# A change to a kernel

A Trainium2 kernel in raw Bass. Each change is traced through the code before it is run; then its result is given, and at the end why.

## The inputs

From the reference program:

~~~python
kernel_name = 'mk_decoder_postln_d2_seqx_r8_5b4922'
~~~

The reference program's inputs, by name, type and shape:

~~~text
x: float32 [8, 128, 256]
ctx_2048: float32 [8, 128, 256]
mask_BxSxS2_ff0: float32 [8, 128, 128]
L0_attn_Wq: float32 [256, 256]
L0_attn_bq: float32 [256]
L0_attn_Wk: float32 [256, 256]
L0_attn_bk: float32 [256]
L0_attn_Wv: float32 [256, 256]
L0_attn_bv: float32 [256]
L0_attn_Wo: float32 [256, 256]
L0_attn_bo: float32 [256]
L0_attn_alibi_slopes: float32 [16]
L0_xattn_ssm_kernel: float32 [16, 256]
L0_xattn_D: float32 [16]
L0_ffn_router_w: float32 [256, 8]
L0_ffn_router_b: float32 [8]
L0_ffn_expert_w: float32 [8, 256, 256]
L0_ffn_expert_b: float32 [8, 256]
L0_ffn_out_w: float32 [256, 256]
L0_ffn_out_b: float32 [256]
L1_attn_Wq: float32 [256, 256]
L1_attn_Wk: float32 [256, 256]
L1_attn_Wv: float32 [256, 256]
L1_attn_Wo: float32 [256, 256]
L1_attn_gamma: float32 [16]
L1_attn_beta: float32 [16]
L1_xattn_wq: float32 [256, 256]
L1_xattn_bq: float32 [256]
L1_xattn_wk: float32 [256, 256]
L1_xattn_bk: float32 [256]
L1_xattn_wv: float32 [256, 256]
L1_xattn_bv: float32 [256]
L1_xattn_wo: float32 [256, 256]
L1_xattn_bo: float32 [256]
L1_ffn_w_gate: float32 [1024, 256]
L1_ffn_w_up: float32 [1024, 256]
L1_ffn_w_down: float32 [256, 1024]
~~~

## The kernel

This version passes the check below. Parts that the changes do not touch are left out, as marked.

~~~python
from contextlib import ExitStack
import concourse.bass as bass
from concourse import mybir
F32 = mybir.dt.float32
BF16 = mybir.dt.bfloat16
ALU = mybir.AluOpType
ACT = mybir.ActivationFunctionType
AX = mybir.AxisListType
B, S, D = 8, 128, 256
H, HD = 16, 16
PAD = 32
LANES, GROUPS = 4, 4
KC = D // 128
MH, MD = 16, 8
E = 8
FF = 1024
FC = FF // 128
LN_EPS = 1e-5
Q_EPS = 1e-8
ACT_EPS = 1e-5
ROUND = 1.5 * 2.0 ** 23
A, MIX, MOE, LIN, CROSS, FFN = range(6)
ATT = {A: 0, LIN: 1, CROSS: 2}
STG = {A: 0, MOE: 1, LIN: 2}
SEMAPHORES = """
x_staged xt_ps xt qk_ps v_ps q_pad k_pad v qt_ps kt_ps qt kt scores scores_read exped probs
pv pv_sb sum_ps rec o_n ot_ps ot out_ps
ln_sum ln_stats ln_mv ln_var ln_rstd x xb den hold stored const_ready pads_ready
qk_c qk_sq qk_var qk_sd qk_rstd
kv y_ps y_q mixed mix_xt_ps mix_xt mix_out_ps toep_ready
moe_xt_ps moe_xt logits gate_logits gate_max gate_shift gate_exp gate_gt gate_eq gate_tie gate_sum
gate_rank gate_top gate_total gate_rec gates h_ps gelu moe_acc moe_ot_ps moe_ot moe_out_ps
bias_parts lin_prep lin_ready cross_prep cross_ready w_int w_int_ps w_scale_ps
x_amax x_scale x_rec x_clip x_add x_int o_amax o_scale o_rec o_clip o_add o_int
ctx_free q_scaled ctx_staged masked maxed  cross_exped pt_ps pt out_scaled
ffn_abs ffn_abs_ps ffn_mean ffn_inv ffn_fac ffn_low ffn_high ffn_ready ffn_xt_ps ffn_xt up_ps silu hid_f ht_ps ht had_ps had_sb gate_ps up_kept
fly1 fly2 z_amax z_scale z_prod z_rec z_prep z_clip z_add z_int zt_ps zt ffn_out_ps x_prep
""".split()
LOADS = "x x_rest const a a_small ctx toep moe moe_small moe_bias lin cross mask ffn0 ffn1 ffn2".split()
def loop(eng, visit, first):
    with eng.Fori(first // 2, B // 2) as t:
        visit(2 * t, 0)
        visit(2 * t + 1, 1)
OPEN, REST = "open", "rest"
def join(tail, last, head, first, after=None, opens=0):
    for k in range(max(last - B + 1, first)):
        if k < opens:
            head(k, k % 2, OPEN)
        if B + k <= last:
            tail(B + k, k % 2)
        if k < opens:
            head(k, k % 2, REST)
        elif k < first:
            head(k, k % 2)
        if after is not None:
            after(k)
def at(s, skew):
    e = s - skew
    return e if not isinstance(s, int) or 0 <= e < B else None
def half_of(n, j):
    return 2 * n - 1 + j
def past(e, first):
    return not isinstance(e, int) or e >= first
def build(nc, t_in, out):
    st = ExitStack()
    with st:
        def sb(name, shape, dt=F32):
            return st.enter_context(nc.sbuf_tensor(name, shape, dt))
        def psum(name, shape, dt=F32):
            return st.enter_context(nc.psum_tensor(name, shape, dt))
        x_res = sb("x_res", [128, B, D])
        ctx_t = sb("ctx_t", [128, KC, B, S])
        mask_sb = sb("mask_sb", [128, B, S])
        ident = sb("ident", [128, 128])
        ident_h = sb("ident_h", [128, 128], BF16)
        keep = sb("keep", [128, 128])
        had = sb("had", [128, 3, 128])
        pos = sb("pos", [128, 2])
        ones = sb("ones", [128, 128])
        neghalf = sb("neghalf", [128, 2 * H])
        euler = sb("euler", [128, E])
        lower = sb("lower", [128, E, E])
        a_wqk = sb("a_wqk", [128, KC, 2 * D])
        a_wv = sb("a_wv", [128, KC, D])
# ... lines 85 to 200 left out
        g2 = psum("g2", [128, 512])
        g3 = psum("g3", [128, 512])
        m = {n: st.enter_context(nc.semaphore(n)) for n in SEMAPHORES}
        load = {n: st.enter_context(nc.semaphore("load_" + n)) for n in LOADS}
        block = st.enter_context(nc.Block())
        def entry(t, b):
            return t[:, b, :] if isinstance(b, int) else t[:, bass.ds(b, 1), :]
        def heads(ap):
            return ap.rearrange("p (h d) -> p h d", d=HD)
        def half(ap):
            return ap.bitcast(BF16)
        @block.sync
        def _(sp):
            def get(dst, name, group):
                sp.dma_start(dst, t_in[name]).then_inc(load[group], 16)
# ... lines 216 to 258 left out
        def _(pe):
            def turn(dst, src, idm, n=KC):
                for c in range(n):
                    last = pe.transpose(dst[:, c * 128:(c + 1) * 128], src[:, c * 128:(c + 1) * 128], idm[:, :])
                return last
            def product(dst, lhs_t, w):
                n = w.shape[1]
                for c in range(n):
                    last = pe.matmul(dst, lhs_t[:, c * 128:(c + 1) * 128], w[:, c, :], start=(c == 0), stop=(c == n - 1))
                return last
            def attention(layer, base, stage_base):
                cross = layer == CROSS
                idm = ident_h if cross else ident
                def weighted_sum(v, vp, halves=(0, 1)):
                    w = probs_t if cross else probs[:, vp, :]
                    pe.wait_ge(m["v"], base + (min(v + 2, B) if isinstance(v, int) else v + 2))
                    for j in halves:
                        if cross:
                            pe.wait_ge(m["pt"], half_of(v + 1, j))
                        else:
                            pe.wait_ge(m["probs"], half_of(base + v + 1, j))
                        for g in range(GROUPS):
                            for i in (2 * j, 2 * j + 1):
                                last = pe.matmul(g2[32 * i:32 * i + 32, g * S:(g + 1) * S], v_aug[:, vp, LANES * g + i, :],
                                                 w[:, i * 512 + g * S:i * 512 + (g + 1) * S], start=True, stop=True)
                    if j == 1:
                        last.then_inc(m["pv"], 1)
                def project(f, p):
                    if cross:
                        pe.wait_ge(m["ctx_staged"], f + 1)
                        ctx = ctx_s[:, p, :, :].rearrange("p c s -> p (c s)")
                        product(g1[:, D:2 * D], ctx, c_wk[:, :, :])
                        pe.wait_ge(m["xt"], base + f + 1)
                        product(g1[:, 0:D], xi_t[:, p, :], c_wint[:, 0, :, :]).then_inc(m["qk_ps"], 1)
                    else:
                        pe.wait_ge(m["xt"], base + f + 1)
                        product(g1[:, :], x_t[:, p, :], (a_wqk if layer == A else l_wqk)[:, :, :]).then_inc(m["qk_ps"], 1)
                def project_values(f, p):
                    first = isinstance(f, int) and f == 0
                    if cross:
                        if first:
                            pe.wait_ge(m["pv_sb"], base)
                        ctx = ctx_s[:, p, :, :].rearrange("p c s -> p (c s)")
                        product(g2[:, 0:D], ctx, c_wv[:, :, :]).then_inc(m["v_ps"], 1)
                    else:
                        if layer == LIN and first:
                            pe.wait_ge(m["moe_ot"], B - 1)
                        product(g2[:, 0:D], x_t[:, p, :], (a_wv if layer == A else l_wv)[:, :, :]).then_inc(m["v_ps"], 1)
                def turn_sums(z, p):
                    if layer > A or past(z, 1):
                        pe.wait_ge(m["ln_sum"], layer * B + z)
                    pe.wait_ge(m["pv_sb"], base + z + 1)
                    turn(g3, o_sum[:, p, :], ident, GROUPS).then_inc(m["sum_ps"], 1)
                def turn_heads(z, p):
                    if cross:
                        pe.wait_ge(m["o_int"], z + 1)
                        turn(half(g3[:, 0:128]), oi[:, p, :], idm).then_inc(m["ot_ps"], 1)
                    else:
                        pe.wait_ge(m["o_n"], base + z + 1)
                        turn(g3, o_n[:, p, :], idm).then_inc(m["ot_ps"], 1)
                def output(z, p):
                    pe.wait_ge(m["ot"], base + z + 1)
                    if cross:
                        product(g3[:, D:2 * D], oi_t[:, p, :], c_wint[:, 1, :, :]).then_inc(m["out_ps"], 1)
                    else:
                        product(g3[:, D:2 * D], o_t[:, p, :], (a_wo if layer == A else l_wo)[:, :, :]).then_inc(m["out_ps"], 1)
                def turn_qk(f, p):
                    n = base + f + 1
                    pe.wait_ge(m["q_pad"], n)
                    turn(g0, q_pad[:, p, :, :].rearrange("p h d -> p (h d)"), ident, GROUPS).then_inc(m["qt_ps"], 1)
                    pe.wait_ge(m["k_pad"], n)
                    turn(g1, k_pad[:, p, :, :].rearrange("p h d -> p (h d)"), ident, GROUPS).then_inc(m["kt_ps"], 1)
                def score(f, v, p):
                    n = base + f + 1
                    pe.wait_ge(m["qt"], n)
                    pe.wait_ge(m["kt"], n)
                    rows = HD + 2 if layer == A else HD
                    for j in range(2):
                        if cross and v is not None:
                            pe.wait_ge(m["pt"], half_of(v + 1, j))
                        elif cross:
                            pe.wait_ge(m["scores_read"], 4 * B)
                        elif past(f, 1):
                            pe.wait_ge(m["scores_read"], half_of(n - 1, j))
                        elif layer == LIN:
                            pe.wait_ge(m["gelu"], E // 2 * B)
                        for g in range(GROUPS):
# ... lines 346 to 351 left out
                def turn_weights(v, vp):
                    for j in range(2):
                        pe.wait_ge(m["cross_exped"], half_of(v + 1, j))
                        for i in (2 * j, 2 * j + 1):
                            last = turn(sc[:, i, :], probs[:, vp, i * 512:(i + 1) * 512], ident, GROUPS)
                        last.then_inc(m["pt_ps"], 1)
                def visit(s, p, part=None):
                    f, v, z = at(s, 0), at(s, 1), at(s, 2)
                    if f is not None and part != REST:
                        if cross:
                            pe.wait_ge(m["x_int"], f + 1)
                            turn(half(g0[:, 0:128]), xi[:, p, :], idm).then_inc(m["xt_ps"], 1)
                        else:
                            pe.wait_ge(m["x_staged"], stage_base + f + 1)
                            turn(g0, xs[:, p, :], idm).then_inc(m["xt_ps"], 1)
                    if z is not None:
                        turn_sums(z, p)
                    if f is not None and part != REST:
                        project(f, p)
                    if part == OPEN:
                        return
                    if layer == A and z is not None:
                        turn_heads(z, p)
                    if f is not None:
                        project_values(f, p)
                    if layer == LIN and z is not None:
                        turn_heads(z, p)
                    if layer == LIN and v is not None:
                        weighted_sum(v, 1 - p, (0,))
                    if z is not None and not cross:
                        output(z, p)
                    if cross and f is None and z is not None:
                        turn_heads(z, p)
                        output(z, p)
                    if f is not None:
                        turn_qk(f, p)
                    if layer == LIN and v is not None:
                        weighted_sum(v, 1 - p, (1,))
                    if layer == A and v is not None:
                        weighted_sum(v, 1 - p)
                    if cross and v is not None:
                        turn_weights(v, 1 - p)
                    if cross and f is not None and z is not None:
                        turn_heads(z, p)
                        output(z, p)
                    if f is not None:
                        score(f, v, p)
                    if cross and v is not None:
                        weighted_sum(v, 1 - p)
                return visit
            pe.wait_ge(load["const"], 48)
            pe.wait_ge(load["a"], 48)
            visit_a = attention(A, 0, 0)
            join(None, 0, visit_a, 2)
            loop(pe, visit_a, 2)
            def cross_weights():
# ... lines 408 to 420 left out
            def convolve(h):
                pe.wait_ge(m["kv"], KC * (h + 1))
                if h >= 2:
                    pe.wait_ge(m["y_q"], KC * (h - 1))
                r = h % 2
                pe.matmul(sc[:, 2 * r, :], toep[:, h, 0:128], kv[:, r, 0, :], start=True, stop=True).then_inc(m["y_ps"], 1)
                pe.matmul(sc[:, 2 * r + 1, :], toep[:, h, 128:256], kv[:, r, 0, :], start=True, stop=False)
                pe.matmul(sc[:, 2 * r + 1, :], toep[:, h, 0:128], kv[:, r, 1, :], start=False, stop=True).then_inc(m["y_ps"], 1)
            pe.wait_ge(m["toep_ready"], 2)
            pe.wait_ge(m["scores_read"], 2 * B)
            for b in range(B):
                if b == B - 1:
                    convolve(0)
                pe.wait_ge(m["x"], b + 1)
                if b >= 2:
                    pe.wait_ge(m["mix_xt"], b - 1)
                turn((g0, g1)[b % 2], x_res[:, b, :], ident).then_inc(m["mix_xt_ps"], 1)
            convolve(1)
            pe.wait_ge(m["mix_xt"], B)
            cross_weights()
            for h in range(2, MH):
                convolve(h)
            pe.wait_ge(m["mixed"], KC * MH)
            for b in range(B):
                if b >= 2:
                    pe.wait_ge(m["ln_sum"], MIX * B + b - 1)
                for c in range(KC):
                    last = pe.transpose((g2, g3)[b % 2][:, c * 128:(c + 1) * 128], o_all[:, c, b, :], ident[:, :])
                last.then_inc(m["mix_out_ps"], 1)
            def visit_moe(s, p):
                f, z = at(s, 0), at(s, 2)
                if f is not None:
                    pe.wait_ge(m["x_staged"], STG[MOE] * B + f + 1)
                    turn(g0, xs[:, p, :], ident).then_inc(m["moe_xt_ps"], 1)
                if z is not None:
                    pe.wait_ge(m["moe_acc"], E * z + E)
                    if isinstance(z, int) and z == B - 1:
                        pe.wait_ge(m["v"], B + 1)
                    turn(g2, o_n[:, p, :], ident).then_inc(m["moe_ot_ps"], 1)
                if f is not None:
                    pe.wait_ge(m["moe_xt"], f + 1)
                    product(g1[:, 0:E], x_t[:, p, :], router_w[:, :, :]).then_inc(m["logits"], 1)
                    for q in range(E // 2):
                        if past(f, 1):
                            pe.wait_ge(m["gelu"], 4 * f - 3 + q)
                        cols = slice(2 * q * D, 2 * (q + 1) * D)
                        pe.matmul(sc[:, q, :], row_sel_h[:, q, :], moe_b3[:, :], start=True, stop=False)
                        for c in range(KC):
                            last = pe.matmul(sc[:, q, :], x_t[:, p, c * S:(c + 1) * S], moe_w[:, c, cols],
                                             start=False, stop=(c == KC - 1))
                        last.then_inc(m["h_ps"], 1)
                        if q == 0 and z is not None:
                            moe_out(z, p)
                else:
                    moe_out(z, p)
            def moe_out(z, p):
                if past(z, 1):
                    pe.wait_ge(m["ln_sum"], MOE * B + z)
                pe.wait_ge(m["moe_ot"], z + 1)
                product(g3[:, 0:D], o_t[:, p, :], out_w[:, :, :]).then_inc(m["moe_out_ps"], 1)
            pe.wait_ge(m["bias_parts"], 6)
            pe.wait_ge(m["cross_ready"], 2)
            pe.wait_ge(load["moe"], 32)
            pe.wait_ge(load["moe_small"], 64)
            join(None, 0, visit_moe, 2)
            loop(pe, visit_moe, 2)
            pe.wait_ge(m["lin_ready"], 1)
            pe.wait_ge(load["lin"], 80)
            visit_lin = attention(LIN, B, STG[LIN] * B)
            def ternary_mean(k, first):
                pe.wait_ge(m["ffn_abs"], k + 1)
                for i in range(first, k + 1):
                    last = pe.matmul(g0[:, i:i + 1], ones[:, :], f_abs[:, i:i + 1], start=True, stop=True)
                last.then_inc(m["ffn_abs_ps"], 1)
                pe.wait_ge(m["ffn_mean"], 1 if k == 1 else 2)
            def after(k):
                if k == 1:
                    ternary_mean(1, 0)
            join(visit_moe, B + 1, visit_lin, 2, after, 2)
            loop(pe, visit_lin, 2)
            visit_cross = attention(CROSS, 2 * B, 0)
            def after(k):
                if k == 1:
                    ternary_mean(2, 2)
            join(visit_lin, B + 1, visit_cross, 2, after, 2)
            loop(pe, visit_cross, 2)
            def rotated(v, p, j):
                if isinstance(v, int) and v == 0 and j == 1:
                    pe.wait_ge(m["ln_sum"], FFN * B)
                if past(v, 1):
                    pe.wait_ge(m["had_sb"], half_of(v, j))
                for q in range(2):
                    dst = (g2, g3)[j][:, q * 256:(q + 1) * 256]
                    lo, hi = (f_ht[:, p, c * 128:(c + 1) * 128] for c in (2 * j + q, 2 * j + q + 4))
                    pe.matmul(dst, lo, had[:, 0:2, :], start=True, stop=False)
                    last = pe.matmul(dst, hi, had[:, 1:3, :], start=False, stop=True)
                last.then_inc(m["had_ps"], 1)
            def visit_ffn(s, p):
                f, v, z = at(s, 0), at(s, 1), at(s, 2)
                if v is not None:
                    pe.wait_ge(m["hid_f"], v + 1)
                    if z is not None and past(z, 1):
                        pe.wait_ge(m["ln_sum"], FFN * B + z)
                    for j in range(2):
                        turn((g0, g1)[j], f_h[:, 1 - p, j * 512:(j + 1) * 512], ident, FC // 2).then_inc(m["ht_ps"], 1)
                    pe.wait_ge(m["ht"], half_of(v + 1, 0))
                if f is not None:
                    pe.wait_ge(m["x_int"], B + f + 1)
                    turn(half(g0[:, 0:128]), xi[:, p, :], ident_h).then_inc(m["ffn_xt_ps"], 1)
                if v is not None:
                    pe.wait_ge(m["ht"], half_of(v + 1, 1))
                    rotated(v, 1 - p, 0)
                if f is not None:
                    pe.wait_ge(m["ffn_xt"], f + 1)
                    if past(f, 1):
                        pe.wait_ge(m["hid_f"], f)
# ... lines 537 to 547 left out
                if z is not None:
# ... lines 549 to 551 left out
                    product(g0[:, D:2 * D], f_zt[:, p, :], f_down[:, :, :]).then_inc(m["ffn_out_ps"], 1)
            def after(k):
                if k == 0:
                    pe.wait_ge(load["mask"], 32)
            join(visit_cross, B + 1, visit_ffn, 2, after)
            loop(pe, visit_ffn, 2)
            join(visit_ffn, B + 1, None, 0)
        @block.scalar
        def _(act):
            def attention(layer, base):
                def banks(j):
                    return sc[:, 2 * j:2 * j + 2, :].rearrange("p i n -> p (i n)")
                def weights(p, j):
                    return probs[:, p, j * 1024:(j + 1) * 1024]
                def summed(v, vp):
                    act.wait_ge(m["pv"], base + v + 1)
                    act.activation(o_sum[:, vp, :], g2[:, :], ACT.Copy).then_inc(m["pv_sb"], 1)
                def turned(n, p):
                    act.wait_ge(m["qt_ps"], n)
                    act.activation(q_t[:, p, :], g0[:, :], ACT.Copy).then_inc(m["qt"], 1)
                    act.wait_ge(m["kt_ps"], n)
                    act.activation(k_t[:, p, :], g1[:, :], ACT.Copy).then_inc(m["kt"], 1)
                def visit(s, p, part=None):
                    f, v = at(s, 0), at(s, 1)
                    n = base + f + 1 if f is not None else None
                    if layer == CROSS:
                        if f is not None and part != REST:
                            act.wait_ge(m["xt_ps"], n)
                            act.activation(xi_t[:, p, :], half(g0[:, 0:128]), ACT.Copy).then_inc(m["xt"], 1)
                        if part == OPEN:
                            return
                        if v is not None:
                            for j in range(2):
                                act.wait_ge(m["maxed"], half_of(v + 1, j))
                                for h in range(j * H // 2, (j + 1) * H // 2):
                                    w = probs[:, 1 - p, h * S:(h + 1) * S]
                                    last = act.activation(w, w, ACT.Exp, bias=mx[:, 1 - p, h:h + 1])
                                last.then_inc(m["cross_exped"], 1)
                        if f is not None:
                            turned(n, p)
                        if v is not None:
                            for j in range(2):
                                act.wait_ge(m["pt_ps"], half_of(v + 1, j))
                                act.activation(probs_t[:, j * 1024:(j + 1) * 1024], banks(j), ACT.Copy).then_inc(m["pt"], 1)
                        if v is not None:
                            summed(v, 1 - p)
                        return
                    if layer == LIN and f is not None:
                        act.wait_ge(m["qk_c"], f + 1)
                        act.activation(qk_sq[:, p, :], qk_c[:, p, :], ACT.Square).then_inc(m["qk_sq"], 1)
                        act.wait_ge(m["qk_var"], f + 1)
                        act.activation(qk_sd[:, p, :], qk_var[:, p, :], ACT.Sqrt, scale=1.0 / HD, bias=eps_col[:, :])\
                           .then_inc(m["qk_sd"], 1)
                    if f is not None:
                        turned(n, p)
                    if v is not None:
                        summed(v, 1 - p)
                    if f is not None:
                        for j in range(2):
                            act.wait_ge(m["scores"], half_of(n, j))
                            if layer == A:
                                act.activation(weights(p, j), banks(j), ACT.Tanh, scale=1.0 / (30.0 * HD ** 0.5))\
                                   .then_inc(m["scores_read"], 1)
                                act.wait_ge(m["scores_read"], half_of(n, j))
                                act.activation(weights(p, j), weights(p, j), ACT.Exp, scale=30.0).then_inc(m["exped"], 1)
                            else:
                                act.activation(weights(p, j), banks(j), ACT.Square, scale=HD ** -0.5).then_inc(m["scores_read"], 1)
                return visit
            visit_a = attention(A, 0)
            join(None, 0, visit_a, 2)
            loop(act, visit_a, 2)
            join(visit_a, B, None, 0)
            for b in range(B):
                act.wait_ge(m["mix_xt_ps"], b + 1)
                act.activation(q_all[:, :, b, :], (g0, g1)[b % 2][:, 0:D].rearrange("p (c s) -> p c s", c=KC), ACT.Copy)\
                   .then_inc(m["mix_xt"], 1)
            act.wait_ge(m["w_int_ps"], 1)
            act.activation(c_wint[:, :, :, :].rearrange("p w c n -> p (w c n)"), half(g0[:, :]), ACT.Copy).then_inc(m["cross_ready"], 1)
            act.wait_ge(m["w_scale_ps"], 1)
            act.activation(c_swb[:, :, :].rearrange("p w n -> p (w n)"), g1[:, :], ACT.Copy).then_inc(m["cross_ready"], 1)
            def visit_moe(s, p):
                f = at(s, 0)
                if f is not None:
                    for q in range(E // 2):
                        act.wait_ge(m["h_ps"], 4 * f + q + 1)
                        act.activation(expert_h[:, p, q, :], sc[:, q, :], ACT.Gelu_apprx_tanh).then_inc(m["gelu"], 1)
            join(None, 0, visit_moe, 2)
            loop(act, visit_moe, 2)
            visit_lin = attention(LIN, B)
            join(None, 0, visit_lin, 2)
            loop(act, visit_lin, 2)
            visit_cross = attention(CROSS, 2 * B)
            join(visit_lin, B, visit_cross, 2, None, 2)
            loop(act, visit_cross, 2)
            def rotated(v, p, j):
                act.wait_ge(m["had_ps"], half_of(v + 1, j))
                act.activation(f_w[:, p, j * 512:(j + 1) * 512], (g2, g3)[j][:, :], ACT.Copy).then_inc(m["had_sb"], 1)
            def visit_ffn(s, p):
                f, v, z = at(s, 0), at(s, 1), at(s, 2)
                if v is not None:
                    for j in range(2):
                        act.wait_ge(m["ht_ps"], half_of(v + 1, j))
                        act.activation(f_ht[:, 1 - p, j * 512:(j + 1) * 512], (g0, g1)[j][:, :], ACT.Copy).then_inc(m["ht"], 1)
                if f is not None:
                    act.wait_ge(m["ffn_xt_ps"], f + 1)
                    act.activation(xi_t[:, p, :], half(g0[:, 0:128]), ACT.Copy).then_inc(m["ffn_xt"], 1)
                if v is not None:
                    rotated(v, 1 - p, 0)
                if f is not None:
                    act.wait_ge(m["gate_ps"], f + 1)
                    act.activation(f_silu[:, p, :], sc[:, 0:2, :].rearrange("p i n -> p (i n)"), ACT.Silu,
                                   scale=fs[:, p, 2:3]).then_inc(m["silu"], 1)
                if v is not None:
                    rotated(v, 1 - p, 1)
                if z is not None:
                    act.wait_ge(m["zt_ps"], z + 1)
                    act.activation(f_zt[:, p, :], half(g1[:, :]), ACT.Copy).then_inc(m["zt"], 1)
            join(visit_cross, B, visit_ffn, 2)
            loop(act, visit_ffn, 2)
            join(visit_ffn, B + 1, None, 0)
        @block.gpsimd
        def _(pool):
            pool.memset(ones[:, :], 1.0).then_inc(m["const_ready"], 1)
            pool.memset(neghalf[:, :], -0.5).then_inc(m["const_ready"], 1)
# ... lines 676 to 678 left out
            def power(dst, base, exponent, done):
                pool.tensor_tensor(dst, base, exponent, ALU.pow).then_inc(done, 1)
            def norms(layer, skew, bias=None):
                def visit(s, p, part=None):
                    if part == REST:
                        return
                    f, z = at(s, 0), at(s, skew)
                    zp = (p + skew) % 2
                    if layer == MOE and f is not None:
                        pool.wait_ge(m["gate_shift"], f + 1)
                        power(ge[:, p, :], euler[:, :], gs[:, p, :], m["gate_exp"])
                    if layer == CROSS and f is not None:
                        if past(f, 2):
                            pool.wait_ge(m["v_ps"], 2 * B + f - 1)
                            pool.sem_inc(m["ctx_free"], 1)
                        src = ctx_t[:, :, f, :] if isinstance(f, int) else ctx_t[:, :, bass.ds(f, 1), :]
                        pool.tensor_copy(ctx_s[:, p, :, :], src).then_inc(m["ctx_staged"], 1)
                    if z is not None:
                        if bias is not None:
                            pool.tensor_tensor(xb[:, zp, :], entry(x_res, z), bias, ALU.add).then_inc(m["xb"], 1)
                        n = layer * B + z + 1
                        pool.wait_ge(m["ln_var"], n)
                        power(rstd[:, zp:zp + 1], veps[:, zp:zp + 1], neghalf[:, 0:1], m["ln_rstd"])
                return visit
            def products(h):
                ch = slice(MD * h, MD * (h + 1))
                if h >= 2:
                    pool.wait_ge(m["y_ps"], 2 * (h - 1))
                for c in range(KC):
                    k = ctx_t[:, c, :, ch]
                    pool.tensor_tensor(kv[:, h % 2, c, :].rearrange("p (b i j) -> p b i j", b=B, i=MD),
                                       k.unsqueeze(3).to_broadcast([128, B, MD, MD]),
                                       k.unsqueeze(2).to_broadcast([128, B, MD, MD]), ALU.mult).then_inc(m["kv"], 1)
# ... lines 712 to 717 left out
            pool.tensor_tensor(toep[:, :, 0:128], toep[:, :, 0:128], direct, ALU.add).then_inc(m["toep_ready"], 1)
            pool.wait_ge(load["ctx"], 16)
            pool.wait_ge(m["bias_parts"], 6)
            products(0)
            products(1)
            pool.wait_ge(load["x"], 16)
            pool.wait_ge(load["x_rest"], 16)
            pool.wait_ge(load["a_small"], 32)
            visit_a = norms(A, 2, a_bias[:, 3, :])
            join(None, 0, visit_a, 2)
            loop(pool, visit_a, 2)
            join(visit_a, B + 1, None, 0)
            for h in range(2, MH):
                products(h)
            for j in range(2):
                cols = slice(j * B // 2, (j + 1) * B // 2)
                pool.wait_ge(m["ln_var"], MIX * B + (j + 1) * B // 2)
                pool.tensor_tensor(mix_rstd[:, cols], mix_veps[:, cols], neghalf[:, 0:B // 2], ALU.pow).then_inc(m["ln_rstd"], B // 2)
            pool.wait_ge(load["moe_small"], 64)
            visit_moe = norms(MOE, 2, out_b[:, :])
            join(None, 0, visit_moe, 2)
            pool.wait_ge(m["x"], MOE * B)
            loop(pool, visit_moe, 2)
            visit_lin = norms(LIN, 2)
            join(visit_moe, B + 1, visit_lin, 2)
            loop(pool, visit_lin, 2)
            pool.wait_ge(load["cross"], 64)
            visit_cross = norms(CROSS, 3, c_bias[:, 3, :])
            def after(k):
                if k == 1:
                    pool.wait_ge(m["x"], CROSS * B)
            join(visit_lin, B + 1, visit_cross, 4, after, 2)
            loop(pool, visit_cross, 4)
            visit_ffn = norms(FFN, 3)
            join(visit_cross, B + 2, visit_ffn, 4)
            loop(pool, visit_ffn, 4)
            join(visit_ffn, B + 2, None, 0)
        @block.vector
        def _(dve):
            def stage(layer, b, p):
                if layer > A:
                    dve.wait_ge(m["x"], (layer - 1) * B + b + 1)
                elif isinstance(b, int) and b == 1:
                    dve.wait_ge(load["x_rest"], 16)
                dve.tensor_scalar(xs[:, p, :], entry(x_res, b), 1.0, None, ALU.mult).then_inc(m["x_staged"], 1)
            def to_integers(src, big8, dst, scalar, factor, lo, hi, clip, add, done, n):
                dve.tensor_scalar(big8, src, scalar, factor, ALU.mult, ALU.mult).then_inc(clip, 1)
                dve.wait_ge(clip, n)
                dve.tensor_scalar(big8, big8, lo, hi, ALU.max, ALU.min).then_inc(add, 1)
                dve.wait_ge(add, n)
                dve.tensor_scalar(dst, big8, ROUND, -ROUND, ALU.add, ALU.add).then_inc(done, 1)
            def int8_scale(am, s, p, done):
                dve.tensor_scalar(s[:, p:p + 1], am[:, p:p + 1], 1.0 / 127.0, Q_EPS, ALU.mult, ALU.max).then_inc(done, 1)
            def norm_stats(n, p):
                dve.wait_ge(m["ln_sum"], n)
                dve.bn_stats(stats[:, p, :], y[:, p, :]).then_inc(m["ln_stats"], 1)
                dve.wait_ge(m["ln_stats"], n)
                dve.sem_inc(m["hold"], 1)
                dve.bn_aggr(mv[:, p, :], stats[:, p, :]).then_inc(m["ln_mv"], 1)
                dve.wait_ge(m["ln_mv"], n)
                dve.tensor_scalar(veps[:, p:p + 1], mv[:, p, 1:2], LN_EPS, None, ALU.add).then_inc(m["ln_var"], 1)
            def norm_apply(b, n, p):
                dve.wait_ge(m["ln_rstd"], n)
                dve.tensor_scalar(entry(x_res, b), y[:, p, :], mv[:, p, 0:1], rstd[:, p:p + 1],
                                  ALU.subtract, ALU.mult).then_inc(m["x"], 1)
            def attention(layer, base):
                bias = c_bias if layer == CROSS else a_bias
                def causal(p, j):
                    w = probs[:, p, j * 1024:(j + 1) * 1024].rearrange("p (h s) -> p h s", s=S)
                    dve.tensor_tensor(w, w, keep[:, :].unsqueeze(1).to_broadcast([128, H // 2, S]), ALU.mult).then_inc(m["probs"], 1)
                def normalise(z, p):
# ... lines 789 to 791 left out
                    total = weighted[:, :, HD]
                    if layer == LIN:
                        dve.tensor_scalar(den[:, p, :], total, LN_EPS, None, ALU.add).then_inc(m["den"], 1)
                        dve.wait_ge(m["den"], z + 1)
# ... lines 796 to 800 left out
                def values(f, p):
                    dve.wait_ge(m["v_ps"], base + f + 1)
                    dst = v_aug[:, p, :, 0:HD]
                    if layer == LIN:
                        dve.tensor_copy(dst, heads(g2[:, 0:D])).then_inc(m["v"], 1)
                    else:
                        dve.tensor_tensor(dst, heads(g2[:, 0:D]), heads(bias[:, 2, :]), ALU.add).then_inc(m["v"], 1)
                def keys(p):
                    dve.tensor_tensor(k_pad[:, p, :, 0:HD], heads(g1[:, D:2 * D]), heads(bias[:, 1, :]), ALU.add).then_inc(m["k_pad"], 1)
                def queries(p):
                    dve.tensor_tensor(q_pad[:, p, :, 0:HD], heads(g1[:, 0:D]), heads(bias[:, 0, :]), ALU.add).then_inc(m["q_pad"], 1)
                def heads_out(z, p):
                    dve.wait_ge(m["ot_ps"], base + z + 1)
                    dve.tensor_copy(o_t[:, p, :], g3[:, 0:D]).then_inc(m["ot"], 1)
                def visit_cross(s, p, part=None):
                    f, v, z, o = at(s, 0), at(s, 1), at(s, 2), at(s, 3)
                    op = 1 - p
# ... lines 818 to 851 left out
                    if f_in is not None:
# ... lines 853 to 855 left out
                        dve.tensor_scalar(xi[:, p, :], x8[:, p, :], ROUND, -ROUND, ALU.add, ALU.add).then_inc(m["x_int"], 1)
                    if part == OPEN:
                        return
                    if v is not None:
                        rows = mask_sb[:, v, :].unsqueeze(1) if isinstance(v, int) else mask_sb[:, bass.ds(v, 1), :]
                        for j in range(2):
                            w = probs[:, op, j * 1024:(j + 1) * 1024].rearrange("p (h s) -> p h s", s=S)
# ... lines 863 to 904 left out
                def visit(s, p, part=None):
                    f, v, z = at(s, 0), at(s, 1), at(s, 2)
                    probs_ready = m["exped" if layer == A else "scores_read"]
                    n = base + f + 1 if f is not None else None
                    if f is not None and part != REST:
                        stage(layer, f, p)
                        dve.wait_ge(m["xt_ps"], n)
                        dve.tensor_copy(x_t[:, p, :], g0[:, 0:D]).then_inc(m["xt"], 1)
                    if part == OPEN:
                        return
                    if z is not None:
                        normalise(z, p)
                    if v is not None:
                        dve.wait_ge(probs_ready, half_of(base + v + 1, 0))
                        causal(1 - p, 0)
                        if layer == LIN:
                            dve.wait_ge(probs_ready, half_of(base + v + 1, 1))
                            causal(1 - p, 1)
                    if f is not None:
                        dve.wait_ge(m["qk_ps"], n)
                        if layer == A:
                            queries(p)
                            keys(p)
                        else:
                            groups = qk_c[:, p, :].rearrange("p (g d) -> p g d", d=HD)
                            dve.tensor_tensor(groups, g1[:, :].rearrange("p (g d) -> p g d", d=HD),
                                              beta[:, :].unsqueeze(1).to_broadcast([128, 2 * H, HD]), ALU.add).then_inc(m["qk_c"], 1)
                    if f is not None and layer == LIN:
                        values(f, p)
                    if z is not None:
                        heads_out(z, p)
                    if f is not None:
                        if layer == A:
                            values(f, p)
                        else:
                            dve.wait_ge(m["qk_sq"], f + 1)
                            dve.tensor_reduce(qk_var[:, p, :], qk_sq[:, p, :].rearrange("p (g d) -> p g d", d=HD), AX.X, ALU.add)\
                               .then_inc(m["qk_var"], 1)
                    if f is not None and layer == LIN:
                        dve.wait_ge(m["qk_sd"], f + 1)
                        dve.reciprocal(qk_rstd[:, p, :], qk_sd[:, p, :]).then_inc(m["qk_rstd"], 1)
                        dve.wait_ge(m["qk_rstd"], f + 1)
                        for j, (dst, done) in enumerate(((q_pad, m["q_pad"]), (k_pad, m["k_pad"]))):
                            dve.tensor_tensor(dst[:, p, :, 0:HD], heads(qk_c[:, p, j * D:(j + 1) * D]),
                                              qk_rstd[:, p, j * H:(j + 1) * H].unsqueeze(2).to_broadcast([128, H, HD]),
                                              ALU.mult).then_inc(done, 1)
                    if v is not None and layer == A:
                        dve.wait_ge(probs_ready, half_of(base + v + 1, 1))
                        causal(1 - p, 1)
                    if z is not None:
                        nz = layer * B + z + 1
                        dve.wait_ge(m["out_ps"], base + z + 1)
                        if layer == A:
                            dve.wait_ge(m["xb"], z + 1)
                            dve.tensor_tensor(y[:, p, :], g3[:, D:2 * D], xb[:, p, :], ALU.add).then_inc(m["ln_sum"], 1)
                        else:
                            dve.tensor_tensor(y[:, p, :], g3[:, D:2 * D], entry(x_res, z), ALU.add).then_inc(m["ln_sum"], 1)
                        norm_stats(nz, p)
                        norm_apply(z, nz, p)
                return visit_cross if layer == CROSS else visit
            dve.memset(q_pad[:, :, :, :], 0.0).then_inc(m["pads_ready"], 1)
            dve.memset(k_pad[:, :, :, :], 0.0).then_inc(m["pads_ready"], 1)
# ... lines 967 to 976 left out
            def bias_parts():
                dve.wait_ge(load["moe_bias"], 48)
                dve.tensor_copy(row_sel_h[:, :, :], row_sel[:, :, :]).then_inc(m["bias_parts"], 1)
                for k in range(2):
                    dve.tensor_copy(moe_part, moe_b).then_inc(m["bias_parts"], 1)
                    dve.wait_ge(m["bias_parts"], 2 * k + 2)
                    dve.scalar_tensor_tensor(moe_b, moe_part, part_sel[:, k:k + 1], moe_b, ALU.mult, ALU.add).then_inc(m["bias_parts"], 1)
                    dve.wait_ge(m["bias_parts"], 2 * k + 3)
                dve.tensor_copy(moe_b3[:, :], moe_b).then_inc(m["bias_parts"], 1)
            def feature_map_weights():
                dve.wait_ge(load["lin"], 80)
                W = l_wqk[:, :, :].rearrange("p c (g d) -> p (c g) d", d=HD)
                G = KC * 2 * H
# ... lines 990 to 1011 left out
            def cross_integers():
                rows = c_raw[:, :, :, :].rearrange("p w c n -> p (w c) n")
                ints = c_int[:, :, :, :].rearrange("p w c n -> p (w c) n")
                dve.wait_ge(m["cross_prep"], 11)
                dve.tensor_scalar(rows, rows, -127.0, 127.0, ALU.max, ALU.min).then_inc(m["cross_prep"], 1)
                dve.wait_ge(m["cross_prep"], 12)
                dve.tensor_scalar(ints, rows, ROUND, -ROUND, ALU.add, ALU.add).then_inc(m["w_int"], 1)
            dve.wait_ge(load["x"], 16)
            visit_a = attention(A, 0)
            def after(k):
                if k == 0:
                    bias_parts()
                elif k == 2:
                    feature_map_weights()
                elif k == 3:
                    cross_scales()
            join(None, 0, visit_a, 4, after)
            loop(dve, visit_a, 4)
            def after(k):
                if k == 0:
                    cross_integers()
            join(visit_a, B + 1, None, 0, after)
            dve.wait_ge(m["mix_xt"], B)
            for h in range(MH):
# ... lines 1036 to 1061 left out
            def mixed_out(j):
                for b in range(j * B // 2, (j + 1) * B // 2):
                    dve.wait_ge(m["ln_rstd"], n0 + (j + 1) * B // 2)
                    dve.tensor_scalar(x_res[:, b, :], x_res[:, b, :], mix_mv[:, b, 0:1], mix_rstd[:, b:b + 1],
                                      ALU.subtract, ALU.mult).then_inc(m["x"], 1)
# ... lines 1067 to 1084 left out
            def weigh(f, p):
                n = f + 1
                dve.wait_ge(m["gate_rank"], n)
                dve.wait_ge(m["gate_exp"], n)
                dve.scalar_tensor_tensor(gtop[:, p, :], grank[:, :], 1.5, ge[:, p, :], ALU.is_lt, ALU.mult).then_inc(m["gate_top"], 1)
                dve.wait_ge(m["gate_top"], n)
                dve.tensor_reduce(gtot[:, p:p + 1], gtop[:, p, :], AX.X, ALU.add).then_inc(m["gate_total"], 1)
                dve.wait_ge(m["gate_total"], n)
                dve.reciprocal(grec[:, p:p + 1], gtot[:, p:p + 1]).then_inc(m["gate_rec"], 1)
                dve.wait_ge(m["gate_rec"], n)
                dve.tensor_scalar(gates[:, p, :], gtop[:, p, :], grec[:, p:p + 1], None, ALU.mult).then_inc(m["gates"], 1)
            def gated_sum(f, p, q):
                dve.wait_ge(m["gelu"], 4 * f + q + 1)
                for j in range(2):
                    e = 2 * q + j
                    src = expert_h[:, p, q, j * D:(j + 1) * D]
                    if e == 0:
                        dve.tensor_scalar(o_n[:, p, :], src, gates[:, p, 0:1], None, ALU.mult).then_inc(m["moe_acc"], 1)
                    else:
                        dve.wait_ge(m["moe_acc"], E * f + e)
                        dve.scalar_tensor_tensor(o_n[:, p, :], src, gates[:, p, e:e + 1], o_n[:, p, :],
                                                 ALU.mult, ALU.add).then_inc(m["moe_acc"], 1)
            def visit_moe(s, p):
                f, v, z = at(s, 0), at(s, 1), at(s, 2)
                if f is not None:
# ... lines 1110 to 1112 left out
                if z is not None:
                    dve.wait_ge(m["moe_ot_ps"], z + 1)
                    dve.tensor_copy(o_t[:, p, :], g2[:, 0:D]).then_inc(m["moe_ot"], 1)
                if v is not None:
                    gated_sum(v, 1 - p, 0)
# ... lines 1118 to 1134 left out
            dve.wait_ge(load["moe_small"], 64)
            def after(k):
                if k == 0:
                    mixed_out(1)
            join(None, 0, visit_moe, 2, after)
            loop(dve, visit_moe, 2)
            def ternary_sum(k):
                dve.wait_ge(load[f"ffn{k}"], 16)
                dve.tensor_reduce(f_abs[:, k:k + 1], w_stage[:, 2048 * (k % 2):2048 * (k % 2 + 1)], AX.X, ALU.add,
                                  apply_absolute_value=True).then_inc(m["ffn_abs"], 1)
            def ternary_scale(first, last, n):
                ks = slice(first, last + 1)
                dve.wait_ge(m["ffn_abs_ps"], n)
                dve.tensor_scalar(f_mean[:, ks], g0[:, ks], 1.0 / (D * FF), ACT_EPS, ALU.mult, ALU.max).then_inc(m["ffn_mean"], 1)
                dve.wait_ge(m["ffn_mean"], n)
                dve.reciprocal(f_inv[:, ks], f_mean[:, ks]).then_inc(m["ffn_inv"], 1)
                for k in range(first, last + 1):
                    dve.tensor_scalar(f_fac[:, k:k + 1], f_mean[:, k:k + 1], 1.0 / (4096.0 if k == 1 else 128.0), None, ALU.mult)\
                       .then_inc(m["ffn_fac"], 1)
                dve.wait_ge(m["ffn_inv"], n)
            def ternary(k):
                src = w_stage[:, 2048 * (k % 2):2048 * (k % 2 + 1)]
                dst = w_tern[:, 2048 * k:2048 * (k + 1)]
                dve.tensor_scalar(src, src, f_inv[:, k:k + 1], -1.0, ALU.mult, ALU.max).then_inc(m["ffn_low"], 1)
                dve.wait_ge(m["ffn_low"], k + 1)
                dve.tensor_scalar(src, src, 1.0, ROUND, ALU.min, ALU.add).then_inc(m["ffn_high"], 1)
                dve.wait_ge(m["ffn_high"], k + 1)
                dve.tensor_scalar(dst, src, ROUND, None, ALU.subtract).then_inc(m["ffn_ready"], 1)
            def after(k):
                if k == 1:
                    ternary_sum(0)
                    ternary_sum(1)
                    ternary_scale(0, 1, 1)
                elif k >= 2:
                    ternary(k - 2)
            visit_lin = attention(LIN, B)
            join(visit_moe, B + 1, visit_lin, 4, after, 2)
            loop(dve, visit_lin, 4)
            def after(k):
                if k == 0:
                    ternary_sum(2)
                elif k == 1:
                    ternary_scale(2, 2, 2)
                    ternary(2)
            visit_cross = attention(CROSS, 2 * B)
            dve.wait_ge(load["mask"], 32)
            join(visit_lin, B + 1, visit_cross, 4, after, 2)
            loop(dve, visit_cross, 4)
            def quantise_x(f, p):
                c = fs[:, p, :]
                x = entry(x_res, f)
                dve.wait_ge(m["x"], (FFN - 1) * B + f + 1)
                dve.sem_inc(m["hold"], 1)
                dve.tensor_reduce(amax[:, p:p + 1], x, AX.X, ALU.max, apply_absolute_value=True).then_inc(m["x_amax"], 1)
                dve.wait_ge(m["x_amax"], B + f + 1)
                dve.tensor_scalar(c[:, 0:1], amax[:, p:p + 1], ACT_EPS, None, ALU.max).then_inc(m["x_scale"], 1)
                dve.wait_ge(m["x_scale"], B + f + 1)
                dve.reciprocal(c[:, 1:2], c[:, 0:1]).then_inc(m["x_rec"], 1)
                dve.tensor_scalar(c[:, 2:3], c[:, 0:1], f_fac[:, 0:1], None, ALU.mult).then_inc(m["x_prep"], 1)
                dve.tensor_scalar(c[:, 3:4], c[:, 0:1], f_fac[:, 1:2], None, ALU.mult).then_inc(m["x_prep"], 1)
                dve.wait_ge(m["x_rec"], B + f + 1)
                to_integers(x, x8[:, p, :], xi[:, p, :], c[:, 1:2], 128.0, -128.0, 127.0,
                            m["x_clip"], m["x_add"], m["x_int"], B + f + 1)
            def rotate(z, p):
                n, c = z + 1, fs[:, p, :]
                w, u, zz = f_w[:, p, :], f_u[:, p, :], f_z[:, p, :]
                dve.wait_ge(m["had_sb"], half_of(n, 1))
                dve.tensor_tensor(u[:, 0:512], w[:, 0:512], w[:, 512:1024], ALU.add).then_inc(m["fly1"], 1)
                dve.tensor_tensor(u[:, 512:1024], w[:, 0:512], w[:, 512:1024], ALU.subtract).then_inc(m["fly1"], 1)
                dve.wait_ge(m["fly1"], 2 * n)
                a, b, d = (t.rearrange("p (a b n) -> p a b n", a=2, b=2) for t in (u, u, zz))
                dve.tensor_tensor(d[:, :, 0, :], a[:, :, 0, :], b[:, :, 1, :], ALU.add).then_inc(m["fly2"], 1)
                dve.tensor_tensor(d[:, :, 1, :], a[:, :, 0, :], b[:, :, 1, :], ALU.subtract).then_inc(m["fly2"], 1)
                dve.wait_ge(m["fly2"], 2 * n)
                dve.tensor_reduce(c[:, 4:5], zz, AX.X, ALU.max, apply_absolute_value=True).then_inc(m["z_amax"], 1)
                dve.wait_ge(m["z_amax"], n)
                dve.tensor_scalar(c[:, 5:6], c[:, 4:5], c[:, 8:9], ACT_EPS, ALU.mult, ALU.max).then_inc(m["z_scale"], 1)
                dve.wait_ge(m["z_scale"], n)
# ... lines 1213 to 1239 left out
            dve.wait_ge(m["ffn_fac"], 3)
            join(visit_cross, B + 2, visit_ffn, 4)
            loop(dve, visit_ffn, 4)
            join(visit_ffn, B + 2, None, 0)
def kernel(**inputs):
    import numpy as np
    import concourse.bacc as bacc
    from concourse.bass_utils import run_bass_kernel_spmd
    def arr(name):
        return np.asarray(inputs[name])
    def rows_in(w):
        return w.T.reshape(-1, 128, w.shape[0]).transpose(1, 0, 2)
    def on_all(*vs):
        return np.stack([np.broadcast_to(v, (128,) + v.shape) for v in vs], 1)
# ... lines 1254 to 1259 left out
    data = {
# ... lines 1261 to 1288 left out
        "part_sel": np.tile(np.array([[0, 0], [-1, 0], [-1, -1]]), (E // 2, 1)),
# ... lines 1290 to 1292 left out
    for name, v in data.items():
        v = np.ascontiguousarray(v, np.float32)
        arrays["in_" + name] = v
        aps[name] = nc.dram_tensor("in_" + name, v.shape, F32, kind="ExternalInput").ap()
    out = nc.dram_tensor("out_0_dram", (B, S, D), F32, kind="ExternalOutput").ap()
# ... lines 1298 to 1300 left out
~~~

## The check

Each version is built for the chip and then run in the instruction-level simulator with its race detector on. The run must end, and the outputs must be finite and agree with the reference within bounds. A version can fail by a data race, a semaphore race, a deadlock, NaN or inf, wrong values, a read of memory that it has not written, or a refusal by the build. The simulator fills memory that was never written with NaN and refuses most reads of bytes that still belong to an earlier tile. The race detector takes semaphore waits and drains, with what follows from them, as order. Queue order serves between TensorE's matmuls and transposes, except in the row-tile case below; on another engine it does not order a compute instruction's write after an earlier compute instruction's read, whatever the distance. It also counts as data races, when nothing orders them, two engines on one PSUM bank and 32-partition quadrant, reads included; two matmuls from different row tiles of one tiling mode into one bank and quadrant; and two Pool instructions in which different Q7 cores both read or both write the same 16 partitions, the cores being counted from each operand's start partition. A wait on an engine's compute instruction covers its earlier compute instructions. Most reads of SBUF or PSUM bytes last written under another tensor's name are refused, padding included.

## Change 1, to the kernel above

~~~diff
--- before.py
+++ after.py
@@ -42,15 +42,18 @@
         visit(2 * t, 0)
         visit(2 * t + 1, 1)
 OPEN, REST = "open", "rest"
-def join(tail, last, head, first, after=None, opens=0):
+def join(tail, last, head, first, after=None, order=None):
     for k in range(max(last - B + 1, first)):
-        if k < opens:
+        opened = order == OPEN and k < first and k < 2
+        if opened:
             head(k, k % 2, OPEN)
+        if order == "all" and k < first:
+            head(k, k % 2)
         if B + k <= last:
             tail(B + k, k % 2)
-        if k < opens:
+        if opened:
             head(k, k % 2, REST)
-        elif k < first:
+        elif order != "all" and k < first:
             head(k, k % 2)
         if after is not None:
             after(k)
@@ -294,15 +297,12 @@
                         pe.wait_ge(m["xt"], base + f + 1)
                         product(g1[:, :], x_t[:, p, :], (a_wqk if layer == A else l_wqk)[:, :, :]).then_inc(m["qk_ps"], 1)
                 def project_values(f, p):
-                    first = isinstance(f, int) and f == 0
                     if cross:
-                        if first:
+                        if isinstance(f, int) and f == 0:
                             pe.wait_ge(m["pv_sb"], base)
                         ctx = ctx_s[:, p, :, :].rearrange("p c s -> p (c s)")
                         product(g2[:, 0:D], ctx, c_wv[:, :, :]).then_inc(m["v_ps"], 1)
                     else:
-                        if layer == LIN and first:
-                            pe.wait_ge(m["moe_ot"], B - 1)
                         product(g2[:, 0:D], x_t[:, p, :], (a_wv if layer == A else l_wv)[:, :, :]).then_inc(m["v_ps"], 1)
                 def turn_sums(z, p):
                     if layer > A or past(z, 1):
@@ -496,13 +496,13 @@
             def after(k):
                 if k == 1:
                     ternary_mean(1, 0)
-            join(visit_moe, B + 1, visit_lin, 2, after, 2)
+            join(visit_moe, B + 1, visit_lin, 2, after, "all")
             loop(pe, visit_lin, 2)
             visit_cross = attention(CROSS, 2 * B, 0)
             def after(k):
                 if k == 1:
                     ternary_mean(2, 2)
-            join(visit_lin, B + 1, visit_cross, 2, after, 2)
+            join(visit_lin, B + 1, visit_cross, 2, after, OPEN)
             loop(pe, visit_cross, 2)
             def rotated(v, p, j):
                 if isinstance(v, int) and v == 0 and j == 1:
@@ -641,7 +641,7 @@
             join(None, 0, visit_lin, 2)
             loop(act, visit_lin, 2)
             visit_cross = attention(CROSS, 2 * B)
-            join(visit_lin, B, visit_cross, 2, None, 2)
+            join(visit_lin, B, visit_cross, 2, None, OPEN)
             loop(act, visit_cross, 2)
             def rotated(v, p, j):
                 act.wait_ge(m["had_ps"], half_of(v + 1, j))
@@ -746,7 +746,7 @@
             def after(k):
                 if k == 1:
                     pool.wait_ge(m["x"], CROSS * B)
-            join(visit_lin, B + 1, visit_cross, 4, after, 2)
+            join(visit_lin, B + 1, visit_cross, 4, after, OPEN)
             loop(pool, visit_cross, 4)
             visit_ffn = norms(FFN, 3)
             join(visit_cross, B + 2, visit_ffn, 4)
@@ -1168,7 +1168,7 @@
                 elif k >= 2:
                     ternary(k - 2)
             visit_lin = attention(LIN, B)
-            join(visit_moe, B + 1, visit_lin, 4, after, 2)
+            join(visit_moe, B + 1, visit_lin, 4, after, "all")
             loop(dve, visit_lin, 4)
             def after(k):
                 if k == 0:
@@ -1178,7 +1178,7 @@
                     ternary(2)
             visit_cross = attention(CROSS, 2 * B)
             dve.wait_ge(load["mask"], 32)
-            join(visit_lin, B + 1, visit_cross, 4, after, 2)
+            join(visit_lin, B + 1, visit_cross, 4, after, OPEN)
             loop(dve, visit_cross, 4)
             def quantise_x(f, p):
                 c = fs[:, p, :]
~~~

### Trace

**Step 1. The hunks.**
- `join`: `opens=0` becomes `order=None`. `OPEN` splits heads k = 0, 1 around the tail, and `"all"` runs the whole head before the tail.
- `project_values`: `pe.wait_ge(m["moe_ot"], B - 1)` is removed ahead of the first LIN write of g2.
- PE and DVE, MOE to LIN: `2` becomes `"all"`. This moves accesses of g0, g1, g2, g3, sc and x_t.
- PE, ACT, Pool and DVE, LIN to CROSS: `2` becomes `OPEN`.

**Step 2. Does `OPEN` keep the old LIN to CROSS order?** The old code split when `k < opens`, with opens 2. The new code splits when `order == OPEN and k < first and k < 2`. `first` is 2 on PE and ACT and 4 on Pool and DVE, so k = 0 and 1 split on all four. At k = 2 and 3 the head runs after the tail through `elif order != "all" and k < first`. Joins without an order also run tail then head. These joins emit the same instructions as before.

**Step 3. The new MOE to LIN order.** On PE, `max(9 - 8 + 1, 2)` = 2 trips: lin(0), moe(8), lin(1), moe(9), `after(1)`, then the loop from lin(2). On DVE there are 4 trips: lin(0), moe(8), lin(1), moe(9), `after(1)`, lin(2), `after(2)`, lin(3), `after(3)`. The old PE order was lin(0) open, moe(8), lin(0) rest, lin(1) open, moe(9), lin(1) rest. ACT keeps moe(0..7) then lin, and Pool keeps its join.

**Step 4. Can lin(0) run before moe(8) without deadlock?** PE waits `x_staged` >= 2*8+1 = 17. DVE `stage` waits x >= 2*8+1 = 17, the MOE result of entry 0, belonging to z = 0 in moe(2). `score` at f = 0 waits gelu >= 32; the h_ps increments behind those were issued by moe(7). The remaining lin(0) waits (`qk_ps` 9, `v_ps` 9, `qk_sq`, `qk_sd`, `q_pad` 9) form a PE, DVE, ACT chain that needs nothing of moe(8). In moe(8), z = 6 waits moe_acc >= 56, which `gated_sum(6)` reaches in DVE moe(7) (part of visit_moe is left out). lin(1) needs probs 17 and 18, made from scores_read 17 and 18 of lin(0). moe(9) needs moe_acc 64 from DVE moe(8). No cycle appears.

**Step 5. Is the removed wait needed by lin(0)'s write of g2?** The preceding g2 write is moe(7), z = 5. `moe_out(5)` in the same visit does `pe.wait_ge(m["moe_ot"], z + 1)`, that is 6, and this increment sits on the DVE copy out of g2. So that reader has finished before `product(g2[:, 0:D], ...)` of lin(0).

**Step 6. moe(8) overwrites g2 after lin(0)'s values.** z = 6 is not B - 1, so `m["v"]` is not waited on. The DVE reader is `dve.tensor_copy(dst, heads(g2[:, 0:D]))`, issued before the q_pad multiply in a LIN visit. PE `turn_qk` in lin(0) waits q_pad >= 9, and a wait on an engine's compute instruction covers its earlier compute instructions. The copy is therefore ordered before moe(8)'s transpose.

**Step 7. lin(1) writes g2 after moe(8).** `moe_out(6)` runs in moe(8)'s else branch and waits moe_ot >= 7, so DVE has read g2. Then `product(g2[:, 0:D], ...)` for f = 1 is ordered. `weighted_sum(0, 0, (0,))` follows, behind `v` >= 8 + min(2, 8) = 10, so values(1) has read g2 too.

**Step 8. Who reads g2 after lin(1)'s weighted sums, and does moe(9) await that reader?** lin(1) has f = 1, v = 0. `weighted_sum(0, 0, (0,))` and `weighted_sum(0, 0, (1,))` write all of g2: 32-partition strips i = 0..3, columns 0 to 511. The last matmul raises pv to 9. ACT then does:

`act.wait_ge(m["pv"], base + v + 1)` and `act.activation(o_sum[:, vp, :], g2[:, :], ACT.Copy).then_inc(m["pv_sb"], 1)`

This reads all of g2 and raises pv_sb to 9. PE's next g2 write is now moe(9), z = 7: `turn(g2, o_n[:, p, :], ident)`, into columns 0 to 255 on all partitions. Formerly moe(9) preceded lin(1)'s weighted sums.

The PE waits between pv = 9 and that transpose:
- `score(1, 0, 1)`: qt >= 10 and kt >= 10. In the ACT visit `turned(n, p)` comes before `summed(v, 1 - p)`, so these cover nothing of the read.
- `score`: scores_read >= half_of(9, j) = 17 and 18. They come from ACT lin(0), also earlier than `summed(0)`.
- moe(9): moe_acc >= 64, from `gated_sum(7)` in DVE moe(8), before DVE lin(1).
- moe(9): v >= 9, from DVE lin(0).

The wait for pv_sb >= 9 is in `turn_sums(0, ...)`, which first runs in lin(2), after moe(9). Part of `score` is left out (lines 346 to 351), but the printed waits sit ahead of it.

**Step 9. Could a transitive path carry the order?** For one, DVE would have to await something ACT issues at or after `summed(0)`, and PE would have to await that DVE instruction. The DVE increments that PE awaits reach k_pad 10 and moe_acc 64. Up to k_pad 10 DVE awaits qk_sq 10, qk_sd 10 and scores_read 18, all earlier on ACT than `summed(0)`. No path exists. So ACT's read and PE's transpose on g2 are unordered, in the same bank, quadrants and bytes. The Trainium skill's PSUM page says that TensorE writing and ScalarE reading one bank and quadrant at once is a collision which the hardware does not arbitrate. Score's matmuls give ACT some time, but elapsed time is no order.

**Step 10. The other moved accesses.** The g3 write by `moe_out(7)` precedes `turn_sums(0)`, which awaits ln_sum 24. g0 in `ternary_mean(1, 0)` follows lin(1)'s score, whose qt 10 wait covers ACT's read of g0. sc in lin(0) stands behind gelu 32. x_t[0] is rewritten after xt_ps 9, which PE issues behind moe(7)'s matmuls. These hold.

**Step 11. Weighing.** The early lin(0) values and the removed wait are covered by moe_ot 6 and q_pad 9. The moved moe(9) transpose is not covered: it overwrites g2 while ACT's pv_sb copy of entry 0 may still be reading it. The missing order does not depend on data, and no printed wait precludes the overlap, so the race detector should report it. No earlier deadlock was found. The forecast is a data race on g2.

Verdict before the run: it fails with a data race (chance of passing: 4 in 100).

### Result

The version failed with a data race.

~~~text
PsumBankConflict: PSUM bank conflict (core 0): PE WRITE(g2) and the earlier Activation READ(g2) both use PSUM bank 6, partitions 0-31, and nothing orders them: the earlier instruction is Activation instruction #109 and engine PE is only synchronized with Activation instructions through #108.
Prior Instruction I-1871 : ACT Activation wait:S[pv]>=9 out=[dt.float32@o_sum_set:[[1024, 128], [1, 512]]] in=[dt.float32@g2_set:[[512, 128], [1, 512]], 0, 1, 0] func=ActivationFunctionType.Copy  update:S[pv_sb]++1
Current Instruction I-815 :  PE Matmult wait:S[v]>=9 out=[dt.float32@g2_set:[[512, 128], [1, 128]]] in=[dt.float32@ident_set:[[128, 128], [1, 128]], dt.float32@o_n_set+256:[[512, 128], [1, 128]]] start_tensor_calc=True stop_tensor_calc=True is_transpose=True tile_size=(128, 128) tile_position=(0, 0) 
~~~

## Trying a fix

Step 8 already found this fault. The Activation read waiting `pv` >= 9 is `summed(0)`; the PE transpose waiting `v` >= 9 is moe(9)'s `turn(g2, o_n[:, p, :], ident)`. PE is synchronized through Activation #108, but the read is #109. Awaiting `pv_sb` >= B + 1 there supplies the missing order.

~~~diff
--- before.py
+++ after.py
@@ -456,5 +456,5 @@
                     pe.wait_ge(m["moe_acc"], E * z + E)
                     if isinstance(z, int) and z == B - 1:
-                        pe.wait_ge(m["v"], B + 1)
+                        pe.wait_ge(m["pv_sb"], B + 1)
                     turn(g2, o_n[:, p, :], ident).then_inc(m["moe_ot_ps"], 1)
                 if f is not None:
~~~

The ninth `pv_sb` increment comes from the copy that reads g2, so the transpose can no longer meet it. ACT reaches it in lin(1) from PE and DVE work issued before moe(9), so no cycle arises. The replaced `v` wait is covered by `weighted_sum(0)`, which awaits `v` >= 10. What remains is a fault hidden in the later moe(9) and lin(2) accesses, or in left-out lines; the printed waits there look sufficient. Chance of passing: 90 in 100.

The patched version passed the check.

The run confirms that the one-line patch removes the reported conflict and that no other fault shows in the check; the patched version was not run on a chip. It cures the fault: the transpose now follows ACT's copy out of g2. The `v` wait given up was redundant, since `weighted_sum(0)` already awaits `v` >= 10. The `"all"` order stays; moe(9)'s transpose merely cannot overlap that copy.

## Why change 1 failed

The deciding rule is in the check and in the Trainium skill's PSUM page: two engines on one bank and quadrant need an order. In the earlier kernel moe(9) preceded lin(1)'s weighted sums, and the first later g2 write came after `turn_sums(0)` had waited for ACT's copy.

A chip is exposed too: the page says the hardware neither arbitrates nor stalls, raises `PSUM_COLLISION` and spoils colliding reads; the transpose also overwrites the bytes. Whether they overlap in time there is not run.

The trace in hindsight. The forecast was right, and step 8 decided it. Step 9 has one false count: "DVE awaits qk_sq 10, qk_sd 10". Those waits use `f + 1` on LIN-only counters, so lin(1) awaits 2 of each; both still come before `summed(0)` on ACT, and the conclusion stands. The result bears out step 9's answer that no transitive path carries the order. Steps 4 and 8 touched left-out lines (visit_moe, score); the message bears out step 8. The trace named no second fault, and the patched version showed none in the check.

To carry over. When a join is reordered so that one layer's whole visit precedes another's, list for each shared PSUM bank and quadrant the new last access by each other engine before each access, and check that the later one awaits, directly or through other waits, that access itself or a later compute instruction or drain of its engine. A wait for an earlier instruction of that engine, such as `qt` >= 10 here, or for the former reader need not cover it.
